# A change to a kernel

A Trainium2 kernel in raw Bass. Each change is traced through the code before it is run; then its result is given, and at the end why.

## The inputs

From the reference program:

~~~python
kernel_name = 'mk_gnn_resnorm_d1_gnn_r8_9e3543'
~~~

The reference program's inputs, by name, type and shape:

~~~text
x: float32 [384, 1024]
src: int32 [6144]
dst: int32 [6144]
edge_type_5: int32 [6144]
L0_gnn_edge_type_weights: float32 [4]
L0_gnn_wq: float32 [1024, 1024]
L0_gnn_bq: float32 [1024]
L0_gnn_wk: float32 [1024, 1024]
L0_gnn_bk: float32 [1024]
L0_gnn_wv: float32 [1024, 1024]
L0_gnn_bv: float32 [1024]
L0_gnn_wiq: float32 [1024, 1024]
L0_gnn_biq: float32 [1024]
L0_gnn_wik: float32 [1024, 1024]
L0_gnn_bik: float32 [1024]
L0_gnn_wiv: float32 [1024, 1024]
L0_gnn_biv: float32 [1024]
L0_gnn_wo: float32 [1024, 1024]
L0_gnn_bo: float32 [1024]
~~~

## The kernel

This version passes the check below. Parts that the changes do not touch are left out, as marked.

~~~python
from contextlib import ExitStack
import concourse.bass as bass
import numpy as np
from concourse import mybir
F32 = mybir.dt.float32
F32R = mybir.dt.float32r
BF16 = mybir.dt.bfloat16
FP16 = mybir.dt.float16
I32 = mybir.dt.int32
ACT = mybir.ActivationFunctionType
ALU = mybir.AluOpType
AX_X = mybir.AxisListType.X
ds = bass.ds
P = 128
N = 384
NT = N // P
F = 1024
KT = F // P
HEADS = 16
D = F // HEADS
PAIRS = HEADS // 2
HALF = 512
ETYPES = 4
LN_EPS = 1e-5
E = 6144
CHUNKS = E // P
GC = 8
GROUPS = CHUNKS // GC
GE = GC * P
WC = 4
WINDOWS = CHUNKS // WC
BEYOND = float(1 << 18)
RING = 4
L1_TILES = 3 * KT
IV_TILE = L1_TILES
PAIR_TILE = IV_TILE + KT
WO_TILE = PAIR_TILE + 2 * PAIRS
TILES = WO_TILE + KT
LAST_TILES = TILES - RING
SCORE_PLACE = 3
TRANSPOSES_FROM, VALUES_FROM = 2, 5
LEAD = 2
POOL_TILE = PAIR_TILE + LEAD
FIRST_TILES = 2
WARM_UP = 9
START = N + FIRST_TILES * P
HALVES = (slice(0, HALF), slice(HALF, F))
V2_PIECES = [[(2 * n + h, HALVES[h]) for h in range(2)] for n in range(NT)]
OUT_PIECES = [[(6, HALVES[0]), (7, HALVES[1])], [(0, HALVES[0]), (1, HALVES[1])],
              [(2, HALVES[0]), (3, slice(HALF, F - HALF // 2)), (4, slice(F - HALF // 2, F))]]
NEG = -3.0e38
UP = float(1 << 15)
SCALE = 1.0 / 8.0
def gnn_layer(nc, start, x_rows, weights, bias_cols, bias_rows, edge_weights, edge_cols, edge_rows,
              key_rows, mask_cells, out):
    with ExitStack() as ctx:
        def sb(name, shape, dt):
            return ctx.enter_context(nc.sbuf_tensor(name, shape, dt))
        def sem(name):
            return ctx.enter_context(nc.semaphore(name))
        x_hi, x_lo = sb("x_hi", [P, KT, N], F32R), sb("x_lo", [P, KT, N], F32R)
        att_hi, att_lo = x_hi, x_lo
        h_hi, h_lo = sb("h_hi", [P, L1_TILES, N], F32R), sb("h_lo", [P, L1_TILES, N], F32R)
        V0 = 2 * KT
        q_hi, k_hi = h_hi[:, V0:V0 + 2, :], h_hi[:, V0 + 2:V0 + 4, :]
        q_lo, k_lo = h_lo[:, V0:V0 + 2, :], h_lo[:, V0 + 2:V0 + 4, :]
        pt_hi, pt_lo = h_hi[:, V0 + 4:V0 + 7, :], h_lo[:, V0 + 4:V0 + 7, :]
        w_raw = sb("w_raw", [P, RING, F], F32)
        w_hi, w_lo = sb("w_hi", [P, RING, F], F32R), sb("w_lo", [P, RING, F], F32R)
        shared = sb("shared", [P, NT * F + 2 * NT * N], F32)
        v2_flat = shared[:, 0:NT * F]
        v2 = v2_flat.rearrange("p (n f) -> p n f", n=NT)
        vp = sb("vp", [P, 2, NT, 4 * D], F32R)
        HIGH, LOW = range(2)
        probs_flat = shared[:, NT * F:NT * F + 2 * NT * N]
        probs = probs_flat.rearrange("p (a n) -> p a n", n=N)
        mask = sb("mask", [P, NT, N], F32)
        ident = sb("ident", [P, P], F32)
        res = sb("res", [P, NT, F], F32)
        scratch = sb("scratch", [P, 3 * 2 * NT * N // 2], F32)
        tables, used = [], 0
        for width in (F, P, 3 * CHUNKS, 2 * P, P, CHUNKS, CHUNKS, CHUNKS, 5 * CHUNKS, CHUNKS):
            tables.append(scratch[:, used:used + width])
            used += width
        row, zeros, ec_flat, er_flat, er_key_flat, key, cell_flat, cell_value, one_value_flat, n_later = tables
        ec = ec_flat.bitcast(I32).rearrange("p (a c) -> p a c", a=3)
        er = er_flat[0:CHUNKS, :].bitcast(I32).rearrange("c (a e) -> c a e", a=2)
        er_key = er_key_flat[0:CHUNKS, :]
        cell = cell_flat.bitcast(I32)
        one_value = one_value_flat.rearrange("p (v c) -> p v c", v=5)
        planes = [scratch[:, NT * N * i:NT * N * (i + 1)].bitcast(FP16) for i in range(3)]
        plane_hi = planes[0].rearrange("p (t n) -> p t n", n=N)
        turned_hi, turned_lo = (p.rearrange("p (h b m q) -> p h b m q", h=2, b=NT, m=NT) for p in planes[1:])
        bcol = sb("bcol", [P, L1_TILES + 2 * PAIRS], F32)
        neg_max, row_sum, row_inv = (sb(n, [P, 2 * NT], F32) for n in ("neg_max", "row_sum", "row_inv"))
        stats = sb("stats", [P, NT, 18], F32)
        mean_var = sb("mean_var", [P, NT, 2], F32)
        std = sb("std", [P, NT], F32)
        rstd, shift = sb("rstd", [P, NT], F32), sb("shift", [P, NT], F32)
        h_hi_flat, h_lo_flat = (h[:, :, :].rearrange("p b n -> p (b n)") for h in (h_hi, h_lo))
        def plane_lo(i):
            return probs[:, i, :].bitcast(FP16)[:, 0:N]
        def w_part(t, s, cols):
            if isinstance(t, int) and t >= LAST_TILES:
                place = slice((t - LAST_TILES) * F + cols.start, (t - LAST_TILES) * F + cols.stop)
                return h_hi_flat[:, place], h_lo_flat[:, place]
            return w_hi[:, s, cols], w_lo[:, s, cols]
        def start_raw(k):
            return shared[:, START * k:START * (k + 1)]
        def x_raw(k):
            return start_raw(k)[:, 0:N]
        def first_raw(k):
            return start_raw(k)[:, N:START].rearrange("p (t c) -> p t c", t=FIRST_TILES)
        def first_part(w, k):
            return w[:, 0:FIRST_TILES, k * P:(k + 1) * P]
        keyb = probs_flat[:, 0:2 * GE].rearrange("p (s e) -> p s e", s=2)
        bo_row = probs_flat[:, 0:F]
        res_flat = res[:, :, :].rearrange("p a b -> p (a b)")
        later = res_flat[:, 0:WC * P // 2].bitcast(BF16)
        unread = res_flat[:, GE:2 * GE].bitcast(mybir.dt.uint8).rearrange("p (s e) -> p s e", s=8)
        ew, ew_abs, ew_exp, ew_ln, ew_pos, soft = (
            sb(n, [P, ETYPES], F32) for n in ("ew", "ew_abs", "ew_exp", "ew_ln", "ew_pos", "soft"))
        att_half, att_sum = (sb(n, [P, N], F32)[:, :] for n in ("att_half", "att_sum"))
        bank = [ctx.enter_context(nc.psum_tensor(f"bank{i}", [P, HALF], F32)) for i in range(8)]
        acc = bank[6:8]
        layer_acc = bank[4:8]
        score_bank = bank[0:6]
        ROW_TILES = (0, 2, 4, 1, 3, 5)
        def pt_bank(g):
            return bank[(0, 2, 1)[g % 3]]
        out_bank = [bank[i] for i in (4, 5)]
        def v_pair(a):
            return v2[:, :, ds(a * P, P)].rearrange("p n (h d) -> p n h d", h=2)
        def v_slots(par, which):
            return vp[:, par, :, :].rearrange("p n (h z d) -> p n h z d", h=2, z=2)[:, :, :, which, :]
        raw_loaded = [sem(f"raw_loaded{s}") for s in range(RING)]
        start_loaded = [sem(f"start_loaded{k}") for k in range(KT)]
        small_loaded = sem("small_loaded")
        edges_loaded = sem("edges_loaded")
        scratch_stored = sem("scratch_stored")
# ... lines 141 to 165 left out
        pt_ready, pt_hi_done, pt_lo_done, pv_done = (
            sem(n) for n in ("pt_ready", "pt_hi_done", "pt_lo_done", "pv_done"))
        inv_ready, plane_hi_done, plane_lo_done = (
            sem(n) for n in ("inv_ready", "plane_hi_done", "plane_lo_done"))
        turned_hi_landed, turned_lo_landed = (
            [sem(f"{n}{h}") for h in range(2)] for n in ("turned_hi_landed", "turned_lo_landed"))
        half_done, sum_done = sem("half_done"), sem("sum_done")
        att_hi_done, att_lo_done = sem("att_hi_done"), sem("att_lo_done")
# ... lines 174 to 182 left out
        def _(sp):
            def ring_tile(s):
                sp.dma_start(w_raw[:, s, :], weights[s, :, :]).then_inc(raw_loaded[s], 16)
            def load_tile(t, s):
                sp.wait_ge(w_hi_done, t - RING + 1)
                if t - RING >= POOL_TILE:
                    sp.wait_ge(w_lo_pool, t - RING + 1 - POOL_TILE)
                else:
                    sp.wait_ge(w_lo_dve, t - RING + 1)
                sp.dma_start(w_raw[:, s, :], weights[ds(t, 1), :, :].rearrange("a p n -> (a p) n"))\
                  .then_inc(raw_loaded[s], 16)
            def load_rows(g, slot):
                sp.dma_start(keyb[:, slot, :], key_rows[ds(g, 1), :].to_broadcast([P, GE]))\
                  .then_inc(rows_loaded, 16)
            def start_block(k):
                sp.dma_start(start_raw(k), start[k, :, :]).then_inc(start_loaded[k], 16)
            def third_tile(h):
                sp.dma_start(w_raw[:, FIRST_TILES, HALVES[h]], weights[FIRST_TILES, :, HALVES[h]])\
                  .then_inc((third_half_loaded, raw_loaded[FIRST_TILES])[h], 16)
            sp.dma_start(start_raw(0)[:, N:START], start[0, :, N:START]).then_inc(first_w_loaded, 16)
            start_block(1)
            start_block(3)
            for k in range(5, KT):
                start_block(k)
            for h in range(2):
                third_tile(h)
            sp.dma_start(er[:, :, :], edge_rows).then_inc(edges_loaded, 16)
            sp.dma_start(ec[:, :, :], edge_cols).then_inc(edges_loaded, 16)
            sp.dma_start(ew[:, :], edge_weights.to_broadcast([P, ETYPES])).then_inc(small_loaded, 16)
            sp.dma_start(bcol[:, :], bias_cols).then_inc(small_loaded, 16)
            ring_tile(3)
            for s in range(FIRST_TILES):
                load_tile(RING + s, s)
            sp.wait_ge(edge_prep, 1)
            sp.dma_start(key_rows.rearrange("g (c e) -> (g c) e", e=P), er_key[:, :]).then_inc(scratch_stored, 16)
            sp.wait_ge(scratch_stored, 16)
            sp.wait_ge(w_lo_dve, FIRST_TILES)
            sp.wait_ge(x_lo_done, KT)
            load_rows(0, 0)
            for s in range(FIRST_TILES, RING):
                load_tile(RING + s, s)
            sp.wait_ge(rows_loaded, 16)
            load_rows(1, 1)
            sp.wait_ge(table_made, 1)
            sp.dma_start(mask_cells.rearrange("(t p n) a -> p t (n a)", t=NT, p=P), mask[:, :, :])\
              .then_inc(table_filled, 16)
            def turn(place):
                i = ROW_TILES[place]
                b, h = divmod(i, 2)
                sp.wait_ge(plane_hi_done, place + 1)
                sp.dma_start_transpose(turned_hi[:, h, b, :, :], plane_hi[:, i, :]).then_inc(turned_hi_landed[h], 16)
                sp.wait_ge(plane_lo_done, place + 1)
                sp.dma_start_transpose(turned_lo[:, h, b, :, :], plane_lo(i)).then_inc(turned_lo_landed[h], 16)
            for t in range(2 * RING, TILES):
                if t == TILES - 1:
                    for place in range(NT):
                        turn(place)
                load_tile(t, t % RING)
                g, s = divmod(t, RING)
                if s == 1 and g < GROUPS:
                    sp.wait_ge(rows_loaded, 16 * g)
                    sp.wait_ge(cells_ready, g - 1)
                    load_rows(g, g % 2)
                if t == IV_TILE + RING + LEAD:
                    sp.wait_ge(cells_ready, GROUPS)
                    sp.dma_start(res[:, :, :], x_rows).then_inc(res_loaded, 16)
                    sp.dma_start(bo_row, bias_rows[1:2, :].to_broadcast([P, F])).then_inc(bo_loaded, 16)
                if t == RING * GROUPS - 1:
                    sp.dma_start(row[:, :], bias_rows[0:1, :].to_broadcast([P, F])).then_inc(biv_loaded, 16)
            for place in range(NT, 2 * NT):
                turn(place)
            for n in range(NT):
                for h, half in enumerate(HALVES):
                    if n < NT - 1:
                        sp.wait_ge(out_act, 2 * n + h + 1)
                    else:
                        sp.wait_ge((out_dve, out_act)[h], (1, 2 * n + 1)[h])
                    sp.dma_start(out[n * P:(n + 1) * P, half], res[:, n, half]).then_inc(stored, 16)
            sp.wait_ge(stored, 16 * 2 * NT)
        @block.gpsimd
        def _(pool):
            nc.gpsimd.memset(later[:, :], 1.0).then_inc(pool_step, 1)
            nc.gpsimd.memset(ident[:, :], 0.0).then_inc(pool_step, 1)
            pool.wait_ge(pool_step, 2)
            nc.gpsimd.affine_select(out=later[:, :], in_=later[:, :], compare_op=ALU.is_gt, fill=0.0, base=0,
                                    pattern=[[1, WC * P]], channel_multiplier=-1).then_inc(consts, 1)
            nc.gpsimd.affine_select(out=ident[:, :], in_=ident[:, :], compare_op=ALU.not_equal, fill=1.0, base=0,
                                    pattern=[[1, P]], channel_multiplier=-1).then_inc(consts, 1)
            def low_part(t, s):
                pool.wait_ge(w_hi_done, t + 1)
                cols = slice(0, F)
                hi, lo = w_part(t, s, cols)
                nc.gpsimd.tensor_tensor(lo, w_raw[:, s, cols], hi.bitcast(F32), ALU.subtract)\
                    .then_inc(w_lo_pool, 1)
            def v_low(a, par):
                pool.wait_ge(vp_hi_done, a + 1)
                highs, lows = v_slots(par, HIGH), v_slots(par, LOW)
                for n in range(NT):
                    ins = nc.gpsimd.tensor_tensor(lows[:, n, :, :], v_pair(a)[:, n, :, :],
                                                  highs[:, n, :, :].bitcast(F32), ALU.subtract)
                ins.then_inc(vp_done, 1)
            def att_low(a):
                pool.wait_ge(att_hi_done, a + 1)
                nc.gpsimd.tensor_tensor(att_lo[:, ds(a, 1), :].rearrange("p a n -> p (a n)"), att_sum,
                                        att_hi[:, ds(a, 1), :].rearrange("p a n -> p (a n)").bitcast(F32),
                                        ALU.subtract).then_inc(att_lo_done, 1)
            pool.wait_ge(table_filled, 16)
            pool.wait_ge(values_ready, 1)
            for w in range(WINDOWS):
# ... lines 292 to 333 left out
        def _(act):
            act.dma_start(x_raw(0), start[0, :, 0:N]).then_inc(start_loaded[0], 16)
            for k in (2, 4):
                act.dma_start(start_raw(k), start[k, :, :]).then_inc(start_loaded[k], 16)
            act.wait_ge(consts_dve, 1)
            nc.scalar.activation(std[:, 0:1], zeros[:, 0:1], ACT.Copy)
            def high_part(t, s, raws):
                act.wait_ge(raw_loaded[s], 16 * (raws - 1 if s < FIRST_TILES else raws))
                nc.scalar.activation(w_part(t, s, slice(0, F))[0], w_raw[:, s, :], ACT.Copy).then_inc(w_hi_done, 1)
            def split(t, s, raws):
                act.wait_ge(tile_done, t - RING + 1)
                high_part(t, s, raws)
            def start_high(k):
                act.wait_ge(start_loaded[k] if k else first_w_loaded, 16)
                nc.scalar.activation(first_part(w_hi, k), first_raw(k), ACT.Copy)\
                    .then_inc(*((first_hi, 1) if k < KT - 1 else (w_hi_done, FIRST_TILES)))
                act.wait_ge(start_loaded[k], 16)
                nc.scalar.activation(x_hi[:, k, :], x_raw(k), ACT.Copy).then_inc(x_hi_done, 1)
            def third_high(h):
                act.wait_ge((third_half_loaded, raw_loaded[FIRST_TILES])[h], 16)
                nc.scalar.activation(w_hi[:, FIRST_TILES, HALVES[h]], w_raw[:, FIRST_TILES, HALVES[h]], ACT.Copy)\
                    .then_inc((third_half_hi, w_hi_done)[h], 1)
            for k in range(KT):
                start_high(k)
            for h in range(2):
                third_high(h)
            act.wait_ge(small_loaded, 32)
            nc.scalar.activation(ew_abs[:, :], ew[:, :], ACT.Abs).then_inc(act_step, 1)
            act.wait_ge(act_step, 1)
            nc.scalar.activation(ew_exp[:, :], ew_abs[:, :], ACT.Exp, scale=-1.0).then_inc(act_step, 1)
            act.wait_ge(act_step, 2)
            nc.scalar.activation(ew_ln[:, :], ew_exp[:, :], ACT.Ln, bias=1.0).then_inc(softplus_ln, 1)
            def group(g, first=False):
                for s in range(RING):
                    t = RING * g + s
                    if not (first and s == 0):
                        high_part(t + LEAD, (s + LEAD) % RING, g + 1 + (s + LEAD) // RING)
                    act.wait_ge(tile_done, t + 1)
                    nc.scalar.activation(h_hi[:, ds(t, 1), :].rearrange("p a n -> p (a n)"), layer_acc[s][:, 0:N],
                                         ACT.Identity, bias=bcol[:, ds(t, 1)]).then_inc(acc_hi, 1)
            group(0, first=True)
            with act.Fori(1, GROUPS) as g:
                group(g)
            for t in range(IV_TILE, PAIR_TILE):
                split(t + LEAD, (t + LEAD) % RING, (t + LEAD) // RING + 1)
                if t == IV_TILE + RING:
                    nc.scalar.activation(ew_abs[:, 0:1], zeros[:, 0:1], ACT.Exp)
            def evacuate(t, u, slot, which):
                act.wait_ge(tile_done, t + 1)
                nc.scalar.activation((q_hi, k_hi)[which][:, slot, :], acc[which][:, 0:N],
                                     ACT.Identity, bias=bcol[:, ds(u, 1)]).then_inc(pair_hi, 1)
            def att_half_out(a, h, scale=1.0):
                pe_groups = 2 * NT * a + (NT + NT * h)
                act.wait_ge(pv_done, pe_groups)
                here, there = slice(h * D, (h + 1) * D), slice((1 - h) * D, (2 - h) * D)
                nc.scalar.activation(att_half[here, :], out_bank[h][there, 0:N], ACT.Copy, scale=scale)\
                    .then_inc(half_done, 1)
            def att_high(a):
                act.wait_ge(sum_done, 2 * a + 2)
                nc.scalar.activation(att_hi[:, ds(a, 1), :].rearrange("p a n -> p (a n)"), att_sum,
                                     ACT.Copy).then_inc(att_hi_done, 1)
            def v_high(a, par):
                nc.scalar.activation(v_slots(par, HIGH), v_pair(a), ACT.Copy).then_inc(vp_hi_done, 1)
            def exps(a, places=range(2 * NT)):
                for place in places:
                    i = ROW_TILES[place]
                    act.wait_ge(masked, 2 * NT * a + (place + 1))
                    nc.scalar.activation(probs[:, i, :], probs[:, i, :], ACT.Exp, bias=neg_max[:, i:i + 1],
                                         scale=-1.0, accum_out=row_sum[:, i:i + 1]).then_inc(exp_done, 1)
            def pt_high(a, groups):
                for g in groups:
                    act.wait_ge(pt_ready, 2 * NT * a + (g + 1))
                    if g >= NT:
                        act.wait_ge(pv_done, 2 * NT * a + (g - NT + 1))
                    nc.scalar.activation(pt_hi[:, g % 3, :], pt_bank(g)[:, 0:N], ACT.Copy)\
                        .then_inc(pt_hi_done, 1)
            def high_planes(places):
                for place in places:
                    i = ROW_TILES[place]
                    act.wait_ge(inv_ready, place + 1)
                    nc.scalar.activation(plane_hi[:, i, :], probs[:, i, :], ACT.Copy, scale=row_inv[:, i:i + 1])\
                        .then_inc(plane_hi_done, 1)
            def turned_high(groups):
                for g in groups:
                    h, m = divmod(g, NT)
                    act.wait_ge(turned_hi_landed[h], 16 * NT)
                    act.wait_ge(pv_done, 2 * NT * (PAIRS - 1) + g - NT + 1)
                    nc.scalar.activation(pt_hi[:, g % 3, :].rearrange("p (b q) -> p b q", b=NT),
                                         turned_hi[:, h, :, m, :], ACT.Copy).then_inc(pt_hi_done, 1)
            def step(j, par, first=0):
                t = PAIR_TILE + 2 * j
                a = j - 1
                s0 = (2 * par + LEAD) % RING
                raws = (t + LEAD) // RING + 1 if isinstance(j, int) else first
                attend = not (isinstance(j, int) and j < 1)
                split(t + LEAD, s0, raws)
                if attend:
                    if isinstance(j, int) and a == 0:
                        act.wait_ge(v2_ready, 2 * NT)
                    if not (isinstance(j, int) and j < 2):
                        att_half_out(a - 1, 1)
                    v_high(a, 1 - par)
                    exps(a, range(0, 5))
                    split(t + LEAD + 1, s0 + 1, raws)
                    exps(a, range(5, 6))
                    pt_high(a, (0, 1))
                evacuate(t, L1_TILES + 2 * j, par, 0)
                if attend:
                    pt_high(a, (2, 3))
                if not (isinstance(j, int) and j < 2):
                    att_high(a - 1)
                if attend:
                    pt_high(a, (4, 5))
                evacuate(t + 1, L1_TILES + 1 + 2 * j, par, 1)
                if attend:
                    att_half_out(a, 0)
                else:
                    split(t + LEAD + 1, s0 + 1, raws)
            step(0, 0)
            step(1, 1)
            with act.Fori(1, PAIRS // 2) as jj:
                step(2 * jj, 0, first=jj + (PAIR_TILE + LEAD) // RING + 1)
                step(2 * jj + 1, 1, first=jj + (PAIR_TILE + 2 + LEAD) // RING + 1)
            a = PAIRS - 1
# ... lines 458 to 468 left out
            high_planes(range(4, 6))
            act.wait_ge(tile_done, WO_TILE)
            for i in range(RING):
                if i == 1:
# ... lines 473 to 475 left out
                if i == 3:
                    att_half_out(a, 0, scale=1.0 / UP)
                    turned_high(range(NT, 2 * NT))
                    att_half_out(a, 1, scale=1.0 / UP)
                    att_high(a)
                high_part(LAST_TILES + i, i, LAST_TILES // RING + 1)
            for n in range(NT):
                act.wait_ge(var_ready, n + 1)
                nc.scalar.activation(std[:, n:n + 1], mean_var[:, n, 1:2], ACT.Sqrt, bias=LN_EPS)\
                    .then_inc(std_ready, 1)
                act.wait_ge(rstd_ready, n + 1)
                for half in HALVES if n < NT - 1 else HALVES[1:]:
                    nc.scalar.activation(res[:, n, half], res[:, n, half], ACT.Identity, bias=shift[:, n:n + 1],
                                         scale=rstd[:, n:n + 1]).then_inc(out_act, 1)
        @block.vector
        def _(dve):
            steps = [0, 0]
            def then_settle(ins):
                steps[1] += 1
                ins.then_inc(dve_step, 1)
                dve.wait_ge(dve_step, steps[0] + steps[1])
            def new_part(before):
                steps[0], steps[1] = before, 0
            nc.vector.memset(zeros[:, :], 0.0).then_inc(consts_dve, 1)
            nc.vector.memset(mask[:, :, :], NEG).then_inc(acc_free, 2)
            def low_part(t, s):
                dve.wait_ge(w_hi_done, t + 1)
                cols = slice(0, F)
                hi, lo = w_part(t, s, cols)
                nc.vector.tensor_tensor(lo, w_raw[:, s, cols], hi.bitcast(F32), ALU.subtract)\
                    .then_inc(w_lo_dve, 1)
            def start_low(k):
                dve.wait_ge(*((first_hi, k + 1) if k < KT - 1 else (w_hi_done, FIRST_TILES)))
                nc.vector.tensor_tensor(first_part(w_lo, k), first_raw(k), first_part(w_hi, k).bitcast(F32),
                                        ALU.subtract)\
                    .then_inc(*((first_lo, 1) if k < KT - 1 else (w_lo_dve, FIRST_TILES)))
                dve.wait_ge(x_hi_done, k + 1)
                nc.vector.tensor_tensor(x_lo[:, k, :], x_raw(k), x_hi[:, k, :].bitcast(F32),
                                        ALU.subtract).then_inc(x_lo_done, 1)
            def third_low(h):
                dve.wait_ge((third_half_hi, w_hi_done)[h], (1, FIRST_TILES + 1)[h])
                nc.vector.tensor_tensor(w_lo[:, FIRST_TILES, HALVES[h]], w_raw[:, FIRST_TILES, HALVES[h]],
                                        w_hi[:, FIRST_TILES, HALVES[h]].bitcast(F32), ALU.subtract)\
                    .then_inc((third_half_lo, w_lo_dve)[h], 1)
            for k in range(KT):
# ... lines 521 to 524 left out
            nc.vector.scalar_tensor_tensor(out=er_key[:, :], in0=er[:, 0, :], scalar=float(N), in1=er[:, 1, :],
                                           op0=ALU.mult, op1=ALU.add).then_inc(edge_prep, 1)
            dve.wait_ge(consts, 2)
            then_settle(nc.vector.scalar_tensor_tensor(out=key[:, :], in0=ec[:, 0, :], scalar=float(N),
                                                       in1=ec[:, 1, :], op0=ALU.mult, op1=ALU.add))
            def value_table():
                then_settle(nc.vector.tensor_scalar(ew_pos[:, :], ew[:, :], 0.0, None, ALU.max))
                dve.wait_ge(softplus_ln, 1)
                then_settle(nc.vector.tensor_tensor(soft[:, :], ew_ln[:, :], ew_pos[:, :], ALU.add))
                then_settle(nc.vector.tensor_scalar(soft[:, :], soft[:, :], 1.0 / SCALE, None, ALU.mult))
                for t in range(NT):
                    block_t = mask[:, t, t * P:(t + 1) * P]
                    ins = nc.vector.tensor_scalar(block_t, ident[:, :], 0.0, NEG, ALU.is_equal, ALU.mult)
                then_settle(ins)
                for t in range(NT):
                    block_t = mask[:, t, t * P:(t + 1) * P]
                    ins = nc.vector.scalar_tensor_tensor(out=block_t, in0=ident[:, :],
                                                         scalar=soft[:, ETYPES - 1:ETYPES], in1=block_t,
                                                         op0=ALU.mult, op1=ALU.add)
                ins.then_inc(table_made, 1)
                for c in range(ETYPES + 1):
                    w = (c - 1) % ETYPES
                    ins = nc.vector.tensor_scalar(one_value[:, c, :], ec[:, 2, :], float(c), soft[:, w:w + 1],
                                                  ALU.is_equal, ALU.mult)
                then_settle(ins)
                nc.vector.reduce_sum(cell_value[:, :], one_value[:, :, :].rearrange("p v c -> p c v"), axis=AX_X)\
                    .then_inc(values_ready, 1)
            def count_later(g, slot, chunks):
                for c in chunks:
                    n = P * (WC - c % WC)
                    nc.vector.scalar_tensor_tensor(
                        out=unread[:, c, 0:n],
                        in0=keyb[:, slot, P * c:P * c + n].rearrange("p a e -> p (a e)"),
                        scalar=key[:, ds(GC * g + c, 1)], in1=later[:, 0:n],
                        op0=ALU.is_equal, op1=ALU.mult, accum_out=n_later[:, ds(GC * g + c, 1)]).then_inc(dve_step, 1)
                    steps[1] += 1
            def choose_cells(g):
                mine = ds(GC * g, GC)
                dve.wait_ge(dve_step, steps[0] + steps[1])
                nc.vector.scalar_tensor_tensor(out=cell[:, mine], in0=n_later[:, mine], scalar=BEYOND,
                                               in1=key[:, mine], op0=ALU.mult, op1=ALU.add)\
                    .then_inc(cells_ready, 1)
            def evacuate(t, s):
                dve.wait_ge(acc_hi, t + 1)
                nc.vector.scalar_tensor_tensor(
                    out=h_lo[:, ds(t, 1), :].rearrange("p a n -> p (a n)"), in0=layer_acc[s][:, 0:N],
                    scalar=bcol[:, ds(t, 1)],
                    in1=h_hi[:, ds(t, 1), :].rearrange("p a n -> p (a n)").bitcast(F32),
                    op0=ALU.add, op1=ALU.subtract).then_inc(acc_free, 1)
            dve.wait_ge(small_loaded, 32)
            def group(g, slot):
                t = RING * g
                for s in range(RING):
                    low_part(t + LEAD + s, (LEAD + s) % RING)
                    if s == 0:
                        dve.wait_ge(rows_loaded, 16 * g + 16)
                    count_later(g, slot, range(2 * s, 2 * s + 1))
                    evacuate(t + s, s)
                    count_later(g, slot, range(2 * s + 1, 2 * s + 2))
                choose_cells(g)
# ... lines 585 to 596 left out
            STEPS_PER_GROUP = GC
# ... lines 598 to 602 left out
            def lows(t):
                low_part(t + LEAD, (t + LEAD) % RING)
# ... lines 605 to 607 left out
            for n in range(NT):
                for h in range(2):
                    if 2 * n + h < 5:
                        dve.wait_ge(v2_acc, 2 * n + h + 1)
                    else:
                        dve.wait_ge(tile_done, PAIR_TILE)
                    nc.vector.tensor_tensor(v2[:, n, h * HALF:(h + 1) * HALF], bank[2 * n + h][:, :],
                                            row[:, h * HALF:(h + 1) * HALF], ALU.add).then_inc(v2_ready, 1)
            def evacuate_pair(u, slot, which):
                dve.wait_ge(pair_hi, (u - L1_TILES) + 1)
                nc.vector.scalar_tensor_tensor(
                    out=(q_lo, k_lo)[which][:, slot, :], in0=acc[which][:, 0:N], scalar=bcol[:, ds(u, 1)],
                    in1=(q_hi, k_hi)[which][:, slot, :].bitcast(F32),
                    op0=ALU.add, op1=ALU.subtract).then_inc(acc_free, 1)
            def add_halves(a, h, scale=None):
                dve.wait_ge(half_done, 2 * a + (h + 1))
                if h == 0 and not (isinstance(a, int) and a == 0):
                    dve.wait_ge(att_lo_done, a)
                here = slice(h * D, (h + 1) * D)
                if scale is None:
                    nc.vector.tensor_tensor(att_sum[here, :], out_bank[h][here, 0:N], att_half[here, :], ALU.add)\
                        .then_inc(sum_done, 1)
                else:
                    nc.vector.scalar_tensor_tensor(out=att_sum[here, :], in0=out_bank[h][here, 0:N], scalar=scale,
                                                   in1=att_half[here, :], op0=ALU.mult, op1=ALU.add)\
                        .then_inc(sum_done, 1)
            def mask_scores(a, place):
                i = ROW_TILES[place]
                dve.wait_ge(scores_ready, 2 * NT * a + (i + 1))
                dve.sem_inc(scores_seen, 1)
                nc.vector.tensor_tensor_reduce(out=probs[:, i, :], in0=score_bank[i][:, 0:N], in1=mask[:, i // 2, :],
                                               scale=-SCALE, scalar=3.0e38, op0=ALU.add, op1=ALU.min,
                                               accum_out=neg_max[:, i:i + 1]).then_inc(masked, 1)
            def normalise(a, places):
                dve.wait_ge(exp_done, 2 * NT * a + (places[-1] + 1))
                tiles = [ROW_TILES[place] for place in places]
                cols = slice(tiles[0], tiles[-1] + 1, 2)
                then_settle(nc.vector.reciprocal(row_inv[:, cols], row_sum[:, cols]))
                for i in tiles:
                    nc.vector.tensor_scalar(probs[:, i, :], probs[:, i, :], row_inv[:, i:i + 1], None,
                                            ALU.mult).then_inc(probs_ready, 1)
            def pt_low(a, groups):
                for g in groups:
                    dve.wait_ge(pt_hi_done, 2 * NT * a + (g + 1))
                    nc.vector.tensor_tensor(pt_lo[:, g % 3, :], pt_bank(g)[:, 0:N],
                                            pt_hi[:, g % 3, :].bitcast(F32), ALU.subtract)\
                        .then_inc(pt_lo_done, 1)
            def invert(a, places):
                dve.wait_ge(exp_done, 2 * NT * a + (places[-1] + 1))
                tiles = [ROW_TILES[place] for place in places]
                cols = slice(tiles[0], tiles[-1] + 1, 2)
                then_settle(nc.vector.tensor_scalar(row_inv[:, cols], row_sum[:, cols], 1.0 / UP, None, ALU.mult))
                then_settle(nc.vector.reciprocal(row_inv[:, cols], row_inv[:, cols]))
                dve.sem_inc(inv_ready, len(places))
            def low_planes(places):
                for place in places:
                    i = ROW_TILES[place]
                    dve.wait_ge(plane_hi_done, place + 1)
                    nc.vector.scalar_tensor_tensor(out=plane_lo(i), in0=probs[:, i, :], scalar=row_inv[:, i:i + 1],
                                                   in1=plane_hi[:, i, :], op0=ALU.mult, op1=ALU.subtract)\
                        .then_inc(plane_lo_done, 1)
            def turned_low(groups):
                for g in groups:
                    h, m = divmod(g, NT)
                    dve.wait_ge(turned_lo_landed[h], 16 * NT)
                    dve.wait_ge(pv_done, 2 * NT * (PAIRS - 1) + g - NT + 1)
                    nc.vector.tensor_copy(pt_lo[:, g % 3, :].rearrange("p (b q) -> p b q", b=NT),
                                          turned_lo[:, h, :, m, :]).then_inc(pt_lo_done, 1)
            def attention(a, u=None, par=None):
                if isinstance(a, int) and a == 0:
                    dve.wait_ge(mask_loaded, 16)
                    dve.wait_ge(res_ready, NT)
                else:
                    dve.wait_ge(pt_ready, 2 * NT * a)
                if not (isinstance(a, int) and a == 0):
                    add_halves(a - 1, 1)
                for place in range(4):
                    mask_scores(a, place)
                normalise(a, (0, 1))
                mask_scores(a, 4)
                normalise(a, (2,))
                mask_scores(a, 5)
                normalise(a, (3, 4))
                pt_low(a, (0,))
                normalise(a, (5,))
                pt_low(a, (1,))
                pt_low(a, (2,))
                if u is not None:
                    evacuate_pair(u, par, 0)
                pt_low(a, (3,))
            def step(j, par):
                t = PAIR_TILE + 2 * j
                a = j - 1
                s0 = (2 * par + LEAD) % RING
                attend = not (isinstance(j, int) and j < 1)
                if attend:
                    attention(a, L1_TILES + 2 * j, par)
                    pt_low(a, (4, 5))
                else:
                    evacuate_pair(L1_TILES + 2 * j, par, 0)
                evacuate_pair(L1_TILES + 1 + 2 * j, par, 1)
                if attend:
                    add_halves(a, 0)
            SOFTMAX_STEPS = 4
# ... lines 712 to 722 left out
            add_halves(a - 1, 1)
            for place in range(4):
                mask_scores(a, place)
            invert(a, (0, 1))
            mask_scores(a, 4)
            invert(a, (2,))
            low_planes((0, 1))
            mask_scores(a, 5)
            for place in range(NT, 2 * NT):
                invert(a, (place,))
                low_planes((place - 1,))
            low_planes((5,))
            turned_low(range(0, NT))
            add_halves(a, 0, scale=1.0 / UP)
            turned_low(range(NT, 2 * NT))
            add_halves(a, 1, scale=1.0 / UP)
            for n in range(NT):
                for i, (b, cols) in enumerate(OUT_PIECES[n]):
# ... lines 741 to 748 left out
                nc.vector.scalar_tensor_tensor(out=shift[:, n:n + 1], in0=mean_var[:, n, 0:1], scalar=-1.0,
                                               in1=rstd[:, n:n + 1], op0=ALU.mult, op1=ALU.mult)\
                    .then_inc(rstd_ready, 1)
            left = res[:, n, HALVES[0]]
            nc.vector.tensor_scalar(left, left, mean_var[:, n, 0:1], rstd[:, n:n + 1],
                                    ALU.subtract, ALU.mult).then_inc(out_dve, 1)
        @block.tensor
        def _(pe):
            def tile_ready(t, pair_tile=False):
                if pair_tile and not (isinstance(t, int) and t < POOL_TILE):
                    pe.wait_ge(w_lo_pool, t + 1 - POOL_TILE)
                else:
                    pe.wait_ge(w_lo_dve, t + 1)
            def by_outputs(out_ps, s, k, moving_hi, moving_lo):
                cols = slice(k * P, (k + 1) * P)
                pe.matmul(out_ps, w_hi[:, s, cols], moving_hi, start=(k == 0), stop=False)
                pe.matmul(out_ps, w_hi[:, s, cols], moving_lo, start=False, stop=False)
                return pe.matmul(out_ps, w_lo[:, s, cols], moving_hi, start=False, stop=(k == KT - 1))
            def by_nodes(pieces, t, left_hi, left_lo, start, stop):
                last = []
                for i, (left, which) in enumerate(((left_hi, 0), (left_hi, 1), (left_lo, 0))):
                    for b, cols in pieces:
                        ins = pe.matmul(bank[b][:, 0:cols.stop - cols.start], left,
                                        w_part(t, t % RING, cols)[which],
                                        start=(start and i == 0), stop=(stop and i == 2))
                        if i == 2:
                            last.append(ins)
                return last
            pe.wait_ge(consts_dve, 1)
            for i in range(WARM_UP):
# ... lines 779 to 781 left out
                def first_products(w, x):
                    for t in range(FIRST_TILES):
                        ins = pe.matmul(layer_acc[t][:, 0:N], w[:, t, cols], x[:, k, :],
                                        start=(k == 0 and w is w_hi and x is x_hi), stop=(k == KT - 1 and x is x_lo))
                        if k == KT - 1 and x is x_lo:
                            ins.then_inc(tile_done, 1)
# ... lines 788 to 827 left out
            def scores(a, par):
                for b in range(NT):
                    q = slice(b * P, (b + 1) * P)
                    if b == NT - 1 and not (isinstance(a, int) and a == 0):
                        pe.wait_ge(sum_done, 2 * a)
                    for left, right in ((q_hi, k_hi), (q_hi, k_lo), (q_lo, k_hi)):
                        for h in range(2):
                            here = slice(h * D, (h + 1) * D)
                            ins = pe.matmul(score_bank[2 * b + h][:, 0:N], left[here, par, q], right[here, par, :],
                                            start=(left is q_hi and right is k_hi), stop=(left is q_lo))
                            if left is q_lo:
                                ins.then_inc(scores_ready, 1)
            def transposes(a, g):
                h, m = divmod(g, NT)
                pe.wait_ge(probs_ready, 2 * NT * a + NT * (h + 1))
                for b in range(NT):
                    ins = pe.transpose(pt_bank(g)[:, b * P:(b + 1) * P],
                                       probs[:, 2 * b + h, m * P:(m + 1) * P], ident[:, :])
                ins.then_inc(pt_ready, 1)
            def values(a, par, g):
                h, m = divmod(g, NT)
                if g == 0:
                    pe.wait_ge(vp_done, a + 1)
# ... lines 851 to 855 left out
                def product(rows, pt, start=False, stop=False):
                    return pe.matmul(out_bank[h][0:rows, 0:N], vp[:, par, m, 2 * h * D:2 * h * D + rows],
                                     pt[:, g % 3, :], start=start, stop=stop)
                both, high = 2 * D, D
# ... lines 860 to 899 left out
            def project(n, k, pieces=slice(None)):
                if n == 0:
                    tile_ready(WO_TILE + k, pair_tile=True)
                    pe.wait_ge(att_lo_done, k + 1)
                cols = slice(n * P, (n + 1) * P)
                return by_nodes(OUT_PIECES[n][pieces], WO_TILE + k, att_hi[:, k, cols], att_lo[:, k, cols],
                                k == 0, k == KT - 1)
            a = PAIRS - 1
# ... lines 908 to 952 left out
_OUT = (N, F)
def kernel(x, src, dst, edge_type_5, L0_gnn_edge_type_weights, L0_gnn_wq, L0_gnn_bq, L0_gnn_wk, L0_gnn_bk,
# ... lines 955 to 958 left out
    def by_out(w):
        return np.asarray(w).reshape(KT, P, KT, P).transpose(0, 3, 2, 1).reshape(KT, P, F)
    def by_in(w):
        return np.asarray(w).T.reshape(KT, P, F)
    x = np.asarray(x)
    pairs = np.stack([by_out(L0_gnn_wiq), by_out(L0_gnn_wik)], axis=1).reshape(2 * PAIRS, P, F)
# ... lines 965 to 983 left out
    args = [nc.dram_tensor(n, v.shape, mybir.dt.from_np(v.dtype), kind="ExternalInput").ap()
            for n, v in arrays.items()]
    key_rows = nc.dram_tensor("key_rows", (GROUPS, GE), F32, kind="Internal").ap()
    mask_cells = nc.dram_tensor("mask_cells", (N * N, 1), F32, kind="Internal").ap()
    out = nc.dram_tensor("out", _OUT, F32, kind="ExternalOutput").ap()
    gnn_layer(nc, *args, key_rows, mask_cells, out)
    r = _run(nc, [arrays], core_ids=[0])
    return r.results[0]["out"]
~~~

## The check

Each version is built for the chip and then run in the instruction-level simulator with its race detector on. The run must end, and the outputs must be finite and agree with the reference within bounds. A version can fail by a data race, a semaphore race, a deadlock, NaN or inf, wrong values, a read of memory that it has not written, or a refusal by the build. The simulator fills memory that was never written with NaN and refuses most reads of bytes that still belong to an earlier tile. The race detector takes semaphore waits and drains, with what follows from them, as order. Queue order serves between TensorE's matmuls and transposes, except in the row-tile case below; on another engine it does not order a compute instruction's write after an earlier compute instruction's read, whatever the distance. It also counts as data races, when nothing orders them, two engines on one PSUM bank and 32-partition quadrant, reads included; two matmuls from different row tiles of one tiling mode into one bank and quadrant; and two Pool instructions in which different Q7 cores both read or both write the same 16 partitions, the cores being counted from each operand's start partition. A wait on an engine's compute instruction covers its earlier compute instructions. Most reads of SBUF or PSUM bytes last written under another tensor's name are refused, padding included.

## Change 1, to the kernel above

~~~diff
--- before.py
+++ after.py
@@ -89,7 +89,7 @@
         cell = cell_flat.bitcast(I32)
         one_value = one_value_flat.rearrange("p (v c) -> p v c", v=5)
         planes = [scratch[:, NT * N * i:NT * N * (i + 1)].bitcast(FP16) for i in range(3)]
-        plane_hi = planes[0].rearrange("p (t n) -> p t n", n=N)
+        plane_hi = planes[0].rearrange("p (h b n) -> p h b n", h=2, b=NT)
         turned_hi, turned_lo = (p.rearrange("p (h b m q) -> p h b m q", h=2, b=NT, m=NT) for p in planes[1:])
         bcol = sb("bcol", [P, L1_TILES + 2 * PAIRS], F32)
         neg_max, row_sum, row_inv = (sb(n, [P, 2 * NT], F32) for n in ("neg_max", "row_sum", "row_inv"))
@@ -98,8 +98,7 @@
         std = sb("std", [P, NT], F32)
         rstd, shift = sb("rstd", [P, NT], F32), sb("shift", [P, NT], F32)
         h_hi_flat, h_lo_flat = (h[:, :, :].rearrange("p b n -> p (b n)") for h in (h_hi, h_lo))
-        def plane_lo(i):
-            return probs[:, i, :].bitcast(FP16)[:, 0:N]
+        plane_lo = [v2[:, h, 0:NT * N // 2].bitcast(FP16).rearrange("p (b n) -> p b n", b=NT) for h in range(2)]
         def w_part(t, s, cols):
             if isinstance(t, int) and t >= LAST_TILES:
                 place = slice((t - LAST_TILES) * F + cols.start, (t - LAST_TILES) * F + cols.stop)
@@ -226,17 +225,18 @@
             sp.wait_ge(table_made, 1)
             sp.dma_start(mask_cells.rearrange("(t p n) a -> p t (n a)", t=NT, p=P), mask[:, :, :])\
               .then_inc(table_filled, 16)
-            def turn(place):
-                i = ROW_TILES[place]
-                b, h = divmod(i, 2)
-                sp.wait_ge(plane_hi_done, place + 1)
-                sp.dma_start_transpose(turned_hi[:, h, b, :, :], plane_hi[:, i, :]).then_inc(turned_hi_landed[h], 16)
-                sp.wait_ge(plane_lo_done, place + 1)
-                sp.dma_start_transpose(turned_lo[:, h, b, :, :], plane_lo(i)).then_inc(turned_lo_landed[h], 16)
+            def turn(h):
+                sp.wait_ge(plane_hi_done, NT * (h + 1))
+                sp.dma_start_transpose(turned_hi[:, h, :, :, :].rearrange("p b m q -> p (b m) q"),
+                                       plane_hi[:, h, :, :].rearrange("p b n -> p (b n)"))\
+                  .then_inc(turned_hi_landed[h], 16)
+                sp.wait_ge(plane_lo_done, NT * (h + 1))
+                sp.dma_start_transpose(turned_lo[:, h, :, :, :].rearrange("p b m q -> p (b m) q"),
+                                       plane_lo[h].rearrange("p b n -> p (b n)"))\
+                  .then_inc(turned_lo_landed[h], 16)
             for t in range(2 * RING, TILES):
                 if t == TILES - 1:
-                    for place in range(NT):
-                        turn(place)
+                    turn(0)
                 load_tile(t, t % RING)
                 g, s = divmod(t, RING)
                 if s == 1 and g < GROUPS:
@@ -249,8 +249,7 @@
                     sp.dma_start(bo_row, bias_rows[1:2, :].to_broadcast([P, F])).then_inc(bo_loaded, 16)
                 if t == RING * GROUPS - 1:
                     sp.dma_start(row[:, :], bias_rows[0:1, :].to_broadcast([P, F])).then_inc(biv_loaded, 16)
-            for place in range(NT, 2 * NT):
-                turn(place)
+            turn(1)
             for n in range(NT):
                 for h, half in enumerate(HALVES):
                     if n < NT - 1:
@@ -411,12 +410,12 @@
                 for place in places:
                     i = ROW_TILES[place]
                     act.wait_ge(inv_ready, place + 1)
-                    nc.scalar.activation(plane_hi[:, i, :], probs[:, i, :], ACT.Copy, scale=row_inv[:, i:i + 1])\
+                    nc.scalar.activation(plane_hi[:, i % 2, i // 2, :], probs[:, i, :], ACT.Copy, scale=row_inv[:, i:i + 1])\
                         .then_inc(plane_hi_done, 1)
             def turned_high(groups):
                 for g in groups:
                     h, m = divmod(g, NT)
-                    act.wait_ge(turned_hi_landed[h], 16 * NT)
+                    act.wait_ge(turned_hi_landed[h], 16)
                     act.wait_ge(pv_done, 2 * NT * (PAIRS - 1) + g - NT + 1)
                     nc.scalar.activation(pt_hi[:, g % 3, :].rearrange("p (b q) -> p b q", b=NT),
                                          turned_hi[:, h, :, m, :], ACT.Copy).then_inc(pt_hi_done, 1)
@@ -663,13 +662,13 @@
                 for place in places:
                     i = ROW_TILES[place]
                     dve.wait_ge(plane_hi_done, place + 1)
-                    nc.vector.scalar_tensor_tensor(out=plane_lo(i), in0=probs[:, i, :], scalar=row_inv[:, i:i + 1],
-                                                   in1=plane_hi[:, i, :], op0=ALU.mult, op1=ALU.subtract)\
+                    nc.vector.scalar_tensor_tensor(out=plane_lo[i % 2][:, i // 2, :], in0=probs[:, i, :], scalar=row_inv[:, i:i + 1],
+                                                   in1=plane_hi[:, i % 2, i // 2, :], op0=ALU.mult, op1=ALU.subtract)\
                         .then_inc(plane_lo_done, 1)
             def turned_low(groups):
                 for g in groups:
                     h, m = divmod(g, NT)
-                    dve.wait_ge(turned_lo_landed[h], 16 * NT)
+                    dve.wait_ge(turned_lo_landed[h], 16)
                     dve.wait_ge(pv_done, 2 * NT * (PAIRS - 1) + g - NT + 1)
                     nc.vector.tensor_copy(pt_lo[:, g % 3, :].rearrange("p (b q) -> p b q", b=NT),
                                           turned_lo[:, h, :, m, :]).then_inc(pt_lo_done, 1)
~~~

### Trace

1. The diff, in order.
- `plane_hi`: same `planes[0]` bytes, viewed as `(h b n)` instead of `(t n)`.
- `plane_lo`: a function over `probs[:, i, :]` becomes two views of `v2[:, h, 0:576]` as FP16, `[P, 3, 384]` each.
- `turn(place)` becomes `turn(h)`: four transposes instead of twelve, waits at `NT * (h + 1)`, one +16 on each `turned_hi_landed[h]` and `turned_lo_landed[h]`.
- SP calls: `turn(0)` before the load of t = 55, `turn(1)` after the loop.
- `high_planes` and `low_planes` index `[i % 2, i // 2]`.
- `turned_high` and `turned_low` wait for 16 instead of 48.

2. Shapes of `plane_hi`. Each plane is `scratch` of NT * N = 1152 fp32, so 2304 fp16. With h=2, b=3, the inferred n is 2304 / 6 = 384. Tile i goes to element offset (i % 2) * 1152 + (i // 2) * 384: i = 0, 2, 4 give 0, 384, 768; i = 1, 3, 5 give 1152, 1536, 1920. All six are disjoint and end at 2304.

3. Shapes of `plane_lo`. `NT * N // 2` is 576 fp32, bitcast to 1152 fp16, which is 3 × 384. `v2` has three blocks of F = 1024, so 0:576 is inside block h for h = 0, 1. In `shared` the views cover columns 0..575 and 1024..1599. The last axis is unit-step, so the bitcast and the split into b, n describe contiguous bytes. The start of the h=1 view is 4096 bytes further on, keeping 32-byte alignment relative to the h=0 view, which itself starts at the tensor's start.

4. Does the merged transpose place blocks where the readers look? Before, the output for (h, b) was `[p, m, q]` = in[q, m*128 + p]. Now the input column is b*384 + m*128 + p = (3b + m)*128 + p, and the output's merged axis `(b m)` is 3b + m. Middle case h=1, b=1, m=2: block 5, input columns 640..767, which is tile i=3, columns 256..383. `turned_hi[:, 1, 1, 2, :]` receives exactly that. The strides of b and m in the output merge, since they are 384 and 128. The mapping holds for last case b=2, m=2: block 8, columns 1024..1151.

5. Is each transpose legal? The Trainium skill's DMA page asks for HWDGE, a 2-byte dtype, partitions in multiples of 16, an SBUF destination and 32-byte alignment. SP issues it, the dtype is fp16, 128 partitions are used, and the output halves start at 1152 fp16 = 2304 bytes = 72 × 32 apart. The column count 1152 is 9 × 128. The skill gives no limit on the width that this meets. All transposes stay on SP, so no second transposing stream appears in the printed lines.

6. Do the producer counts match? `ROW_TILES = (0, 2, 4, 1, 3, 5)`, so places 0, 1, 2 are h=0 and places 3, 4, 5 are h=1. `turn(0)` waits `plane_hi_done` ≥ 3, then `plane_lo_done` ≥ 3. DVE does `low_planes((0, 1))`, then in the loop place 3 → `low_planes((2,))`, place 4 → (3), place 5 → (4), then (5). So count 3 means tiles 0, 2, 4 and count 6 adds 1, 3, 5. The matching `plane_hi_done` counts come from `high_planes` in place order; part of its calls are in lines left out, with `high_planes(range(4, 6))` printed last.

7. Consumer counts: each of the four landed semaphores receives one DMA of +16, and `turned_high` / `turned_low` wait for 16. The Trainium skill's DMA page says that the full increment means that all data landed. With a single DMA per semaphore, no other increments can meet the wait. Groups g = 0..2 read h=0, g = 3..5 read h=1; every b is covered by the one DMA.

8. Could holding the first high transpose until count 3 make a cycle? SP formerly also had to reach hi 3 and lo 3 before loading tile 55. Count lo 3 needs DVE to pass `mask_scores(a, 5)` and `invert(a, (3,))`, which need scores and exps, and `plane_hi_done` 3, which needs `inv_ready` 3. None of these printed waits names `turned_*_landed`. The readers of a landed semaphore sit later: `low_planes((5,))` precedes `turned_low`, and on ACT the printed `turned_high` call follows `high_planes(range(4, 6))`. The largest threshold SP meets before tile 55 is unchanged, and the same holds for the tail. No cycle opens.

9. Who else touches the new `plane_lo` bytes? `v_pair(a)` reads v2 columns 128a..128a+127 in each block. Columns 0..575 belong to a = 0..4. For a = 7 the columns are 896..1023; for a = 5, 6 they are 640..895. So values for the last pairs are untouched, even if `v_high(7)` or `v_low(7)` is still running.

10. Are reads for a ≤ 4 ordered before the DVE write? ACT's `v_high(4)` precedes its later `plane_hi_done` increments, and DVE waits `plane_hi_done, place + 1` right before each write. Pool's `v_low(4)` increments `vp_done` to 5 on its last instruction. PE's `values` waits `vp_done, a + 1` at g == 0; `att_half_out(4, ...)` waits `pv_done`, increments `half_done`, and DVE's `add_halves(4, ...)` waits on it. The chain reaches DVE long before pair 7. Both WAR edges close.

11. The older DVE writes of v2 (`then_inc(v2_ready, 1)`) are followed by ACT's `wait_ge(v2_ready, 2 * NT)` and, through ACT's later increments, by DVE's wait, so the same-engine overwrite is ordered. The startup users `start_raw(k)` of `shared` finish before those v2 writes, through the tiles they feed. All of this is one tensor, `shared`, so no change of name arises.

12. Does the split layout collide during transposes? While SP reads `plane_hi` half 0, ACT writes half 1 at fp16 offset 1152 upward. While SP reads v2 block 0, DVE writes block 1. The old write over `probs` is gone; `probs` is now only read by `low_planes`. No later printed writer of v2 exists, and the final outputs use `res`, not `shared`.

13. Old contents of `planes[0]`: `row` (fp32 0..1023) and `zeros` (1024..1151). Tile 2 now lands at fp32 192..383 instead of 384..575, still inside `row`. `row`'s printed readers are the v2 additions on DVE, ordered by `v2_ready`. `zeros` is covered only by tile 5, fp32 960..1151, as its offset 1920 is the same in both layouts; ACT's earlier reads of it are followed by increments that DVE waits on before `inv_ready` returns to ACT. `turned_*` occupy the same bytes, and are first written no earlier relative to their producers.

14. Operands: `low_planes` writes fp16 SBUF from fp32 `probs`, a `[P, 1]` scalar and fp16 `plane_hi`, `[P, 384]` each, on full partitions. The same value is computed as before, so precision is unchanged. ACT's output is `[P, 384]` in SBUF.

15. Weighing: the riskiest new access is the DVE write into v2 columns 0..575 while the last pair still uses v2. It is closed by `ds(a * P, P)` starting at 896 for a = 7, and by the `vp_done` → `pv_done` → `half_done` chain for older pairs. Next is the 1152-column transpose, whose block order matches in step 4. Remaining doubt lies in the builder's handling of the wider transpose and in the left-out lines. The forecast is a pass.

Verdict before the run: it passes the check (chance of passing: 89 in 100).

### Result

The version passed the check. It also gave the right result on a Trainium2 chip.

## Why change 1 passed

A near version deadlocked:

~~~text
DeadlockException: Deadlock detected!
simulate(): machine quiescent with 8 timeline(s) still parked — deadlock:
  The program has branches, so an instruction said to be still to come may never run.
  Core 0: ACT is stuck at I-1057 (EventSemaphore, just before kernel.py:420): turned_hi_landed0 (Sem160) is 16 and must be >= 48. Everything found on this core that adds to it has run; SP I-245 (DmaTransposeAnt, kernel.py:230) is the last in program order.
[cut]
~~~

From that version to this one:

~~~diff
--- before.py
+++ after.py
@@ -416,5 +416,5 @@
                 for g in groups:
                     h, m = divmod(g, NT)
-                    act.wait_ge(turned_hi_landed[h], 16 * NT)
+                    act.wait_ge(turned_hi_landed[h], 16)
                     act.wait_ge(pv_done, 2 * NT * (PAIRS - 1) + g - NT + 1)
                     nc.scalar.activation(pt_hi[:, g % 3, :].rearrange("p (b q) -> p b q", b=NT),
@@ -669,5 +669,5 @@
                 for g in groups:
                     h, m = divmod(g, NT)
-                    dve.wait_ge(turned_lo_landed[h], 16 * NT)
+                    dve.wait_ge(turned_lo_landed[h], 16)
                     dve.wait_ge(pv_done, 2 * NT * (PAIRS - 1) + g - NT + 1)
                     nc.vector.tensor_copy(pt_lo[:, g % 3, :].rearrange("p (b q) -> p b q", b=NT),
~~~

The easiest place to break this change is the count of transposes per landed semaphore. The old `turn(place)` put three +16 increments on each of `turned_hi_landed[h]` and `turned_lo_landed[h]`, one per block b. The new `turn(h)` issues one merged `dma_start_transpose` per semaphore, so each ends at 16. The lines that keep it right are `act.wait_ge(turned_hi_landed[h], 16)` and `dve.wait_ge(turned_lo_landed[h], 16)`.

The near version kept `16 * NT`, which is 48. Its message names ACT: `turned_hi_landed0` "is 16 and must be >= 48", with everything found that adds to it already run. The DVE wait at 48 would likely stall the same way; the printed part does not name it.

The deciding rule comes from the code and the message: a threshold must be reachable by the increments issued. The DMA skill page adds that the full 16 of one DMA means that all its data landed, so 16 also suffices.

The data side holds too. Merged block 3b + m is columns m*128 onward of tile 2b + h, as `turned_hi[:, h, :, m, :]` expects. The new `plane_lo` takes v2 columns 0..575 of blocks 0 and 1, while the last pair's `ds(a * P, P)` starts at 896.

The trace in hindsight. Step 7 decided it: one DMA of +16 per landed semaphore against a wait for 16. Steps 4, 9 and 10 closed the layout and reuse risks.

Step 12 is false where it says "`probs` is now only read by `low_planes`": `high_planes` also reads `probs[:, i, :]`, and in the last pair `mask_scores` and `exps` write it. The conclusion does not rest on this.

Steps 6 and 8 rest partly on left-out `high_planes` and `turned_high` calls, and step 10 on the unprinted `pv_done` increments. The pass settles these for this version. The build, simulator and chip results also settle the doubt about the 1152-column transpose.

To carry over. When several DMAs that increment one semaphore are merged into one, recount the total it can reach and compare every wait on it on each engine, then check that the merged axis order still matches what the readers index.
